# A change to a kernel

A Trainium2 kernel in Tile. Each change is traced through the code before it is run; then its result is given, and at the end why.

## The inputs

From the reference program:

~~~python
kernel_name = 'mk_vit_tower_d2_tok_img256_9cb0e7'
~~~

The reference program's inputs, by name, type and shape:

~~~text
x: float32 [4, 3, 224, 224]
L0_tok_ln1_g: float32 [192]
L0_tok_ln1_b: float32 [192]
L0_tok_W1: float32 [192, 256]
L0_tok_b1: float32 [256]
L0_tok_ln2_g: float32 [256]
L0_tok_ln2_b: float32 [256]
L0_tok_Wp1: float32 [256, 256]
L0_tok_bp1: float32 [256]
L0_tok_lnp_g: float32 [256]
L0_tok_lnp_b: float32 [256]
L0_tok_Wp2: float32 [256, 256]
L0_tok_bp2: float32 [256]
L0_attn_gamma: float32 [256]
L0_attn_beta: float32 [256]
L0_attn_Wq: float32 [256, 256]
L0_attn_Wk: float32 [256, 256]
L0_attn_Wv: float32 [256, 256]
L0_attn_Wg: float32 [256, 256]
L0_attn_bg: float32 [256]
L0_attn_Wo: float32 [256, 256]
L0_attn_bo: float32 [256]
L0_ffn_router_w1: float32 [256, 128]
L0_ffn_router_b1: float32 [128]
L0_ffn_router_w2: float32 [128, 6]
L0_ffn_router_b2: float32 [6]
L0_ffn_expert_w1: float32 [6, 256, 256]
L0_ffn_expert_b1: float32 [6, 256]
L0_ffn_expert_w2: float32 [6, 256, 256]
L0_ffn_expert_b2: float32 [6, 256]
L0_ffn_expert_w3: float32 [6, 256, 256]
L0_ffn_expert_b3: float32 [6, 256]
L1_attn_W_qkv: float32 [256, 768]
L1_attn_b_qkv: float32 [768]
L1_attn_W_out: float32 [256, 256]
L1_attn_b_out: float32 [256]
L1_ffn_sW1: float32 [256, 256]
L1_ffn_sb1: float32 [256]
L1_ffn_sW2: float32 [256, 128]
L1_ffn_sb2: float32 [128]
L1_ffn_sW3: float32 [128, 256]
L1_ffn_sb3: float32 [256]
L1_ffn_eW1: float32 [4, 256, 128]
L1_ffn_eb1: float32 [4, 128]
L1_ffn_eW2: float32 [4, 128, 64]
L1_ffn_eb2: float32 [4, 64]
L1_ffn_eW3: float32 [4, 64, 256]
L1_ffn_eb3: float32 [4, 256]
L1_ffn_gW: float32 [256, 4]
L1_ffn_gb: float32 [4]
~~~

## The kernel

This version passes the check below. Parts that the changes do not touch are left out, as marked.

~~~python
import math
from contextlib import ExitStack
import concourse.bass as bass
import concourse.tile as tile
from concourse import mybir
from concourse.masks import make_identity
from concourse._compat import with_exitstack
F32 = mybir.dt.float32
I32 = mybir.dt.int32
AF = mybir.ActivationFunctionType
ALU = mybir.AluOpType
AX = mybir.AxisListType
P = 128
TT = 112
NI = 4
TPI = 7
NT = NI * TPI
SEQ = TPI * TT
TOK = NI * SEQ
REP = 3
D = 256
PATCH = 8
CH = 3
# ... lines 24 to 26 left out
GT = 4
GN = GT * TT
HALF = SEQ // 2
E0 = 6
E1 = 4
BLK = 256
NBLK = (2 * TOK - E0) // BLK + E0
QMAX = -(-TOK // BLK)
CAP = QMAX * BLK
DUMMY = E0 * CAP
XROWS = DUMMY + BLK
EW = 6 * D + 4
HEADS = 8
CHEAD = D // HEADS
@with_exitstack
def tile_vit_tower(ctx: ExitStack, tc: tile.TileContext, a: dict, out: bass.AP):
    nc = tc.nc
    const = ctx.enter_context(tc.tile_pool(name="const", bufs=1))
    res = ctx.enter_context(tc.tile_pool(name="res", bufs=1))
    small = ctx.enter_context(tc.tile_pool(name="small", bufs=3))
    layer0 = ctx.enter_context(ExitStack())
    wts = layer0.enter_context(tc.tile_pool(name="wts", bufs=1, side="right"))
    psum = ctx.enter_context(tc.tile_pool(name="psum", bufs=7, space=bass.MemoryType.PSUM))
    psum_s = ctx.enter_context(tc.tile_pool(name="psum_s", bufs=1, space=bass.MemoryType.PSUM))
# ... lines 51 to 53 left out
    def copy_out(dst, src):
        turn[0] += 1
        if turn[0] % 2:
            nc.scalar.copy(dst, src)
        else:
            nc.vector.tensor_copy(dst, src)
# ... lines 60 to 67 left out
    eps = const.tile([P, 1], F32, tag="eps", name="eps")
# ... lines 69 to 73 left out
    headmask = const.tile([P, P], F32, tag="headmask", name="headmask")
# ... lines 75 to 78 left out
    rank = {}
    for n in (E0, E1):
        rank[n] = const.tile([P, n], F32, tag=f"rank{n}", name=f"rank{n}")
        for j in range(n):
            nc.vector.memset(rank[n][:, j : j + 1], float(n - j))
    allones = const.tile([TT, TT], F32, tag="allones", name="allones")
    nc.gpsimd.memset(allones, 1.0)
    before = const.tile([TT, TT], F32, tag="before", name="before")
# ... lines 87 to 90 left out
    base0 = const.tile([TT, E0], F32, tag="base0", name="base0")
    for e in range(E0):
        nc.vector.memset(base0[:, e : e + 1], float(CAP * e))
    NQ = QMAX * E0
# ... lines 95 to 109 left out
    pt = ps_tile("ptable")
# ... lines 111 to 113 left out
    rows = {}
    plan = []
    def want(key, src, n, width=P):
        rows[key] = sum(k for _, k, _ in plan)
        plan.append((src, n, width))
    for key, name in (
        ("ln2_g", "L0_tok_ln2_g"), ("ln2_b", "L0_tok_ln2_b"), ("lnp_g", "L0_tok_lnp_g"),
        ("lnp_b", "L0_tok_lnp_b"), ("gamma", "L0_attn_gamma"), ("beta", "L0_attn_beta"),
        ("bg", "L0_attn_bg"), ("router_b1", "L0_ffn_router_b1"), ("sb1", "L1_ffn_sb1"),
        ("sb2", "L1_ffn_sb2"),
    ):
        want(key, a[name].rearrange("(r p) -> r p", p=P), a[name].shape[0] // P)
    want("bv", a["L1_attn_b_qkv"][2 * D : 3 * D].rearrange("(r p) -> r p", p=P), 2)
    want("eb1_0", a["L0_ffn_expert_b1"].rearrange("e (r p) -> (e r) p", p=P), 2 * E0)
    want("eb2_0", a["L0_ffn_expert_b2"].rearrange("e (r p) -> (e r) p", p=P), 2 * E0)
    want("eb1_1", a["L1_ffn_eb1"], E1)
    want("eb2_1", a["L1_ffn_eb2"].rearrange("(r i) k -> r (i k)", i=2), E1 // 2)
    nrows = sum(k for _, k, _ in plan)
    stage = const.tile([nrows, P], F32, tag="stage", name="stage")
    nc.vector.memset(stage, 0.0)
    r0 = 0
    for src, n, width in plan:
        nc.gpsimd.dma_start(out=stage[r0 : r0 + n, :width], in_=src)
        r0 += n
# ... lines 138 to 143 stand in the diff
        nc.gpsimd.dma_start(out=t, in_=src.partition_broadcast(TT))
        return t
    def weight(pool, key, src, p=P, eng=nc.sync):
        k, n = src.shape
        t = pool.tile([p, k // p, n], F32, tag=key, name=key)
        eng.dma_start(out=t, in_=src.rearrange("(c p) n -> p c n", p=p))
# ... lines 150 to 156 stand in the diff
    for b in range(NI):
        for c in range(CH):
            eng = nc.sync if (b * CH + c) % 2 else nc.scalar
            eng.dma_start(
                out=img[b * HP : (b + 1) * HP, c].rearrange("h p w q -> h (p w q)"),
                in_=a["x"][b, c].rearrange("(h p) w -> h (p w)", p=PATCH),
            )
    dram = ctx.enter_context(tc.tile_pool(name="dram", bufs=1, space=bass.MemoryType.DRAM))
    xrows = dram.tile([XROWS, D], F32, tag="xrows", name="xrows")
    yrows = dram.tile([XROWS, D], F32, tag="yrows", name="yrows")
    ln1 = tokp.tile([2, PD], F32, tag="ln1", name="ln1")
    nc.gpsimd.dma_start(out=ln1[:1], in_=a["L0_tok_ln1_g"].unsqueeze(0))
    nc.gpsimd.dma_start(out=ln1[1:], in_=a["L0_tok_ln1_b"].unsqueeze(0))
# ... lines 170 to 174 left out
        nc.sync.dma_start(out=W1[p0 : p0 + f1 - f0, i, :], in_=by_ch[c, s0 : s0 + f1 - f0, :])
    b1 = spread(tokp, "b1", a["L0_tok_b1"])
    Wp1 = weight(tokp, "Wp1", a["L0_tok_Wp1"])
    bp1 = spread(tokp, "bp1", a["L0_tok_bp1"])
    Wp2 = weight(tokp, "Wp2", a["L0_tok_Wp2"])
# ... lines 180 to 200 stand in the diff
        n = min(8, (XROWS - r) // P)
        for rows_ in (xrows, yrows):
            nc.sync.dma_start(
                out=rows_[r : r + n * P, :].rearrange("(p k) d -> p (k d)", k=n),
                in_=nothing[:, : n * D],
            )
    h = res.tile([TT, NT, D], F32, tag="h", name="h")
    wk = res.tile([TT, 2, NT], F32, tag="wk", name="wk")
    pos = res.tile([TT, 2, NT], I32, tag="pos", name="pos")
    def ln_stats(src, n, twice=False):
        st = small.tile([TT, GT, 6], F32, tag="st", name="st")
        mv = small.tile([TT, GT, 2], F32, tag="mv", name="mv")
        for j in range(n):
            nc.vector.bn_stats(st[:, j, :], src(j))
            nc.vector.bn_aggr(mv[:, j, :], st[:, j, :])
# ... lines 216 to 226 left out
    def normalised(src, n, twice=False):
        mv, r = ln_stats(src, n, twice)
        xn = norm[0].tile([TT, GT, D], F32, tag="xn", name="xn")
        for j in range(n):
            nc.vector.tensor_scalar(
                xn[:, j, :], src(j), mv[:, j, 0:1], r[:, j : j + 1], ALU.subtract, ALU.mult
            )
        return xn
    def transposed(xn, n, put):
        for c in range(2):
            pt = ps_tile("pt")
            for j in range(n):
                nc.tensor.transpose(
                    pt[:, j * TT : (j + 1) * TT], xn[:, j, c * P : (c + 1) * P], ident[:TT, :TT]
                )
            put(c, pt[:, : n * TT])
    def mm_t(n, w, wcols, xT, name, chunks=2):
        pm = ps_tile(name)
        for c in range(chunks):
            nc.tensor.matmul(
                pm[: wcols.stop - wcols.start, :n], w[:, c, wcols], xT(c),
                start=(c == 0), stop=(c == chunks - 1),
            )
        return pm[: wcols.stop - wcols.start, :n]
    def mm_rows(tiles, xT, w, name, chunks=2):
        pm = ps_tile(name)[:TT].rearrange("p (t d) -> p t d", t=2)
        for i, t in enumerate(tiles):
            for c in range(chunks):
                nc.tensor.matmul(
                    pm[:, i, :], xT(c, t), w[:, c, :], start=(c == 0), stop=(c == chunks - 1)
                )
        return pm[:, : len(tiles), :]
    def over(vec, n):
        return vec.unsqueeze(1).to_broadcast([TT, n, vec.shape[1]])
    def halves(tiles):
        return [tiles[i : i + 2] for i in range(0, len(tiles), 2)]
    groups = [list(range(g, g + GT)) for g in range(0, NT, GT)]
    def cut(t0, n):
        return slice(t0 * TT, (t0 + n) * TT)
    with tc.tile_pool(name="tokw", bufs=2) as work:
# ... lines 267 to 278 left out
            r = work.tile([TT, GT], F32, tag="pr", name="pr")
# ... lines 280 to 327 left out
        with tc.manual_schedule(engines={mybir.EngineType.DVE, mybir.EngineType.PE}):
# ... lines 329 to 336 left out
                    pc = ps_tile("pc")
# ... lines 338 to 340 left out
        def added(pm_of, dst, bias, stats):
            st = mv = None
            if stats:
                st = small.tile([TT, GT, 6], F32, tag="st", name="st")
                mv = small.tile([TT, GT, 2], F32, tag="mv", name="mv")
            for two in halves(range(GT)):
                pm = pm_of(two)
# ... lines 348 to 357 left out
        def rows_of(y, stats):
            mv, r = stats
            nc.vector.reciprocal(r, r)
            xn = work.tile([TT, GT, D], F32, tag="xn", name="xn")
# ... lines 362 to 367 left out
        def turned_rows(xn, func, g, b):
            xT = work.tile([P, 2, GN], F32, tag=f"xT{g}", name=f"xT{g}")
            def put(c, pt):
                nc.scalar.activation(xT[:, c, :], pt, func, scale=col(g, c), bias=col(b, c))
            transposed(xn, GT, put)
            return xT
        second, third = {}, {}
        for g in range(len(groups) + 2):
# ... lines 376 to 379 left out
            if g < len(groups):
                t0 = groups[g][0]
# ... lines 382 to 386 left out
            if 1 <= g <= len(groups):
                y2 = work.tile([TT, GT, D], F32, tag="y2", name="y2", bufs=1)
                stats2 = added(
                    lambda two: mm_rows(two, lambda c, j: tT[:, c, cut(j, 1)], Wp1, "pwp1"),
                    y2, bp1, True,
                )
            if g < len(groups):
                second[g] = rows_of(y, stats)
            if g >= 2:
                t2 = groups[g - 2][0]
                added(
                    lambda two: mm_rows(two, lambda c, j: sT[:, c, cut(j, 1)], Wp2, "pwp2"),
                    h[:, t2 : t2 + GT, :], bp2, False,
                )
# ... lines 401 to 493 stand in the diff
        def t3(tag, e=E):
            return small.tile([TT, GT, e], F32, tag=f"{tag}{E}", name=tag)[:, :n, :]
        def t2(tag):
            return small.tile([TT, GT], F32, tag=tag, name=tag)[:, :n]
        rk = rank[E][:TT].unsqueeze(1).to_broadcast([TT, n, E])
        m = t2("m")
        nc.vector.tensor_reduce(m, lg, AX.X, ALU.max)
        nc.vector.tensor_tensor(lg, lg, b(m), ALU.subtract)
        p = t3("p")
        nc.scalar.activation(p, lg, AF.Exp)
        z = t2("z")
        nc.vector.tensor_reduce(z, p, AX.X, ALU.add)
        nc.vector.reciprocal(z, z)
        nc.vector.tensor_tensor(p, p, b(z), ALU.mult)
# ... lines 508 to 510 left out
        left = p
        for k in range(2):
            mk = t2(f"mk{k}")
            nc.vector.tensor_reduce(mk, left, AX.X, ALU.max)
            sel = t3(f"sel{k}")
# ... lines 516 to 520 left out
            if k == 0:
                left = t3("left")
                nc.vector.scalar_tensor_tensor(left, sel, -2.0, p, ALU.mult, ALU.add)
        sel = chosen[0]
# ... lines 525 to 527 left out
        nc.vector.reciprocal(z, z)
        w = t3("w", E + 1)
        nc.vector.memset(w[:, :, E : E + 1], 1.0)
        nc.vector.tensor_tensor(w[:, :, :E], ex, b(z), ALU.mult)
        return w
    def weights_t(pool, w, n, E):
        pw = psum_s.tile([P, 512], F32, tag="pss", name="pw")
        for j in range(n):
            nc.tensor.transpose(pw[:E, j * TT : (j + 1) * TT], w[:, j, :E], ident[:TT, :TT])
        wT = pool.tile([8, GN], F32, tag="wT", name="wT")
        nc.vector.tensor_copy(wT[:E, : n * TT], pw[:E, : n * TT])
        return wT[:E]
    def layer_input(pool, t0, n, name):
        xn = normalised(lambda j: h[:, t0 + j, :], n)
# ... lines 542 to 559 stand in the diff
        nc.vector.tensor_reduce(mean, qkw, AX.X, ALU.add)
        nc.vector.tensor_scalar(mean, mean, 1.0 / D, None, ALU.mult)
        nc.vector.tensor_tensor(
            qkw, qkw, mean.unsqueeze(3).to_broadcast([P, 2, 2, D]), ALU.subtract
        )
        qkb = bqkv[:, : 2 * D].rearrange("p (i d) -> p i d", i=2)
        meanb = w1p.tile([TT, 2], F32, tag="meanb", name="meanb")
        nc.vector.tensor_reduce(meanb, qkb, AX.X, ALU.add)
        nc.vector.tensor_scalar(meanb, meanb, 1.0 / D, None, ALU.mult)
        nc.vector.tensor_tensor(
            qkb, qkb, meanb.unsqueeze(2).to_broadcast([TT, 2, D]), ALU.subtract
        )
        WvT = w1p.tile([P, 2, D], F32, tag="WvT", name="WvT")
        pt = ps_tile("pwv").rearrange("p (k i) -> p k i", k=2)
        for k in range(2):
            for c in range(2):
                nc.tensor.transpose(
                    pt[:, k, c * P : (c + 1) * P],
                    Wqkv[:, c, 2 * D + k * P : 2 * D + (k + 1) * P], ident,
                )
        nc.vector.tensor_copy(WvT, pt)
        Wvo = w1p.tile([P, 2, D], F32, tag="Wvo", name="Wvo")
        for c in range(2):
            pw = ps_tile("pwvo")[:, :D]
            for k in range(2):
                nc.tensor.matmul(
                    pw, WvT[:, k, c * P : (c + 1) * P], Wout[:, k, :],
                    start=(k == 0), stop=(k == 1),
                )
            nc.scalar.copy(Wvo[:, c, :], pw)
        bvs = w1p.tile([P, 2, P], F32, tag="bvs", name="bvs")
        for k in range(2):
            nc.vector.tensor_copy(bvs[:, k, :], col("bv", k).to_broadcast([P, P]))
        bvo = w1p.tile([P, D], F32, tag="bvo", name="bvo")
        pw = ps_tile("pbvo")[:, :D]
        for k in range(2):
            nc.tensor.matmul(pw, bvs[:, k, :], Wout[:, k, :], start=(k == 0), stop=(k == 1))
        nc.vector.tensor_copy(bvo, pw)
# ... lines 598 to 735 stand in the diff
        )
        used = small.tile([NQ, 1], F32, tag="used", name="used", bufs=1)
        nc.vector.tensor_tensor(used, pn[:NQ, :1], tcol[:, 0:1], ALU.is_gt)
        pp = psum_s.tile([P, 512], F32, tag="pss", name="pplace")
        nc.tensor.matmul(pp[:NQ, :1], before[:NQ, :NQ], used, start=True, stop=True)
        place = small.tile([NQ, 1], F32, tag="place", name="place", bufs=1)
        nc.vector.tensor_copy(place, pp[:NQ, :1])
        here = small.tile([NQ, NBLK], F32, tag="here", name="here", bufs=1)
        nc.vector.tensor_scalar(here, blk, place, used, ALU.is_equal, ALU.mult)
        pm = psum_s.tile([P, 512], F32, tag="pss", name="pmeta")
        for k in range(3):
            nc.tensor.matmul(
                pm[:1, k * NBLK : (k + 1) * NBLK], tcol[:, k + 1 : k + 2], here,
                start=True, stop=True,
            )
# ... lines 751 to 756 stand in the diff
    eW1 = [weight(fw1, f"eW1_{e}", a["L1_ffn_eW1"][e]) for e in range(E1)]
    eW2 = fw1.tile([P, E1, 64], F32, tag="eW2", name="eW2")
    nc.sync.dma_start(out=eW2, in_=a["L1_ffn_eW2"].rearrange("e k n -> k e n"))
    eW3 = fw1.tile([P, E1 // 2, D], F32, tag="eW3", name="eW3")
    nc.sync.dma_start(out=eW3, in_=a["L1_ffn_eW3"].rearrange("(r i) k n -> (i k) r n", i=2))
    gW = weight(fw1, "gW", a["L1_ffn_gW"])
    gb = spread(fw1, "gb", a["L1_ffn_gb"])
    lastb = fw1.tile([E1 + 1, D], F32, tag="lastb", name="lastb")
    nc.gpsimd.dma_start(out=lastb[:E1], in_=a["L1_ffn_eb3"])
    nc.gpsimd.dma_start(out=lastb[E1 : E1 + 1], in_=a["L1_ffn_sb3"].unsqueeze(0))
    halfsel = fw1.tile([E1, E1 // 2, P], F32, tag="halfsel", name="halfsel")
# ... lines 768 to 775 left out
    lina = linear.enter_context(tc.tile_pool(name="lina", bufs=2, reuse_waits="tile"))
# ... lines 777 to 779 left out
    xTs, qTs, uks, qks, sums, gs, kvos, stats, ys = ({} for _ in range(9))
    def fetch(u):
        if u >= len(units):
            return
        b, j0, n = units[u]
        y = ys[u] = lina.tile([TT, GT, 2, D], F32, tag="ys", name="ys", bufs=3)
        for j in range(n):
            for k in range(2):
                t = b * TPI + j0 + j
                got = nc.gpsimd.indirect_dma_start(
                    out=y[:, j, k, :], out_offset=None, in_=yrows[:, :],
                    in_offset=bass.IndirectOffsetOnAxis(ap=pos[:, k, t : t + 1], axis=0),
                )
                tc.add_to_no_dep_group("fetched", got.ins)
    def stats_one(u, j):
        if u >= len(units) or j >= units[u][2]:
            return
        b, j0, n = units[u]
# ... lines 798 to 803 left out
        if j == 0:
            st = small.tile([TT, GT, 6], F32, tag="st", name="st")
            mv = small.tile([TT, GT, 2], F32, tag="mv", name="mv")
            stats[u] = st, mv
        st, mv = stats[u]
# ... lines 809 to 813 left out
        b, j0, n = units[u]
        t0 = b * TPI + j0
        st, mv = stats.pop(u)
# ... lines 817 to 830 left out
        xT = xTs[u] = lina.tile([P, 2, GN], F32, tag="lxT", name="lxT", bufs=4)
        transposed(xas[u % 4], n, lambda c, pt: copy_out(xT[:, c, : n * TT], pt))
    work = layer0.enter_context(
        tc.tile_pool(name="blocks", bufs=2, side="right", reuse_waits="tile")
# ... lines 835 to 868 left out
        pt = ps_tile("ptb").rearrange("p (c n) -> p c n", c=2)
# ... lines 870 to 874 left out
        xT = inT[i] = work.tile([P, 2, BLK], F32, tag="xTb", name="xTb")
# ... lines 876 to 879 left out
        dst = work.tile([P, 2, BLK], F32, tag=f"hb{k}", name=f"hb{k}")
# ... lines 881 to 896 left out
        pm = ps_tile("pyb").rearrange("p (t d) -> p t d", t=2)
# ... lines 898 to 910 left out
        put = nc.sync.dma_start(
            out=yrows[bass.ds(rowof.pop(i), BLK), :].rearrange("(t p) d -> p t d", p=P), in_=y
        )
        tc.declare_no_dep(put.ins, group="fetched", reason="other rows")
    after = {}
    for u, (b, j0, n) in enumerate(units[:3]):
        last = (b * TPI + j0 + n) * TT
        after[u] = min(NBLK, E0 * -(-last // BLK)) - 1
    assert after[0] < after[1] < after[2] == NBLK - 1
    with tc.manual_schedule(engines={mybir.EngineType.DVE, mybir.EngineType.SP}):
# ... lines 921 to 944 left out
    lin = linear.enter_context(tc.tile_pool(name="lin", bufs=2, reuse_waits="tile"))
    def q_k(u):
        n = units[u][2]
        xT = xTs[u]
        qk = qks[u] = lin.tile([TT, GT, 2 * D], F32, tag="qk", name="qk")
        ss = small.tile([TT, GT, 2], F32, tag="ss", name="ss")
        s4 = small.tile([TT, GT], F32, tag="s4", name="s4")
        junk = lin.tile([TT, D], F32, tag="junk", name="junk", bufs=1)
# ... lines 953 to 970 left out
        b, j0, n = units[u]
# ... lines 972 to 989 left out
        b, j0, n = units[u]
        if j0 == 0:
            acc = sums[b] = lin.tile([TT, 2, D], F32, tag="acc", name="acc")
# ... lines 993 to 1000 left out
        qT = qTs[u] = lin.tile([P, 2, GN], F32, tag="lqT", name="lqT", bufs=3)
        transposed(qks.pop(u), n, lambda c, pt: copy_out(qT[:, c, : n * TT], pt))
    def k_x(b):
        acc = sums.pop(b)
        pn = psum_s.tile([P, 512], F32, tag="pss", name="pn")
# ... lines 1006 to 1029 left out
        pt = ps_tile("pgT").rearrange("p (i c) -> p i c", i=2)
# ... lines 1031 to 1051 left out
        b, j0, n = units[u]
        xT, qT, kvo = xTs.pop(u), qTs.pop(u), kvos[b]
        for two in halves(range(n)):
# ... lines 1055 to 1097 left out
    with tc.tile_pool(name="ffn1", bufs=2) as work:
        norm[0] = work
        nxt = layer_input(work, 0, GT, "xT1")
        for tiles in groups:
            t0 = tiles[0]
            xT = nxt
            pg = psum_s.tile([P, 512], F32, tag="pss", name="pgate")
# ... lines 1105 to 1122 left out
            s2 = work.tile([P, GN], F32, tag="rT", name="s2")
# ... lines 1124 to 1187 left out
~~~

## The check

Each version is built for the chip and then run in the instruction-level simulator with its race detector on. The run must end, and the outputs must be finite and agree with the reference within bounds. A version can fail by a data race, a semaphore race, a deadlock, NaN or inf, wrong values, a read of memory that it has not written, or a refusal by the build. The simulator fills memory that was never written with NaN and refuses most reads of bytes that still belong to an earlier tile. Tile gives a tile its slot at its first write; tiles of one tag take their slots in the order in which the code first writes them, while other ready work may be reordered; a deadlock over slots is found when the kernel is built.

## Change 1, to the kernel above

~~~diff
--- before.py
+++ after.py
@@ -138,6 +138,8 @@
     cols = const.tile([P, nrows], F32, tag="cols", name="cols")
     def col(key, i=0, n=P):
         return cols[:n, rows[key] + i : rows[key] + i + 1]
+    def col2(key):
+        return cols[:, rows[key] : rows[key] + 2]
     def spread(pool, key, src):
         n = src.shape[0]
         t = pool.tile([TT, n], F32, tag=key, name=key)
@@ -150,7 +152,7 @@
         return t
     attention = ctx.enter_context(ExitStack())
     attw = attention.enter_context(tc.tile_pool(name="attw", bufs=1))
-    norm = [attention.enter_context(tc.tile_pool(name="norm", bufs=2))]
+    norm = [None]
     tok = ctx.enter_context(ExitStack())
     tokp = tok.enter_context(tc.tile_pool(name="tok", bufs=1))
     img = tokp.tile([TT, CH, PATCH, HP, PATCH], F32, tag="img", name="img")
@@ -180,21 +182,14 @@
     bp2 = spread(tokp, "bp2", a["L0_tok_bp2"])
     Wk = weight(attw, "Wk", a["L0_attn_Wk"])
     Wv = weight(attw, "Wv", a["L0_attn_Wv"])
+    bo = spread(attw, "bo", a["L0_attn_bo"])
     Wq = weight(attw, "Wq", a["L0_attn_Wq"])
     Wg = weight(attw, "Wg", a["L0_attn_Wg"])
     Wo = weight(attw, "Wo", a["L0_attn_Wo"])
-    bo = spread(attw, "bo", a["L0_attn_bo"])
     rw1 = weight(wts, "rw1", a["L0_ffn_router_w1"])
     rw2 = wts.tile([P, E0], F32, tag="rw2", name="rw2")
     nc.sync.dma_start(out=rw2, in_=a["L0_ffn_router_w2"])
     rb2 = spread(wts, "rb2", a["L0_ffn_router_b2"])
-    ew = wts.tile([P, E0, EW], F32, tag="ew", name="ew")
-    for e in range(E0):
-        for i, name in enumerate(("expert_w1", "expert_w2", "expert_w3")):
-            nc.sync.dma_start(
-                out=ew[:, e, i * 2 * D : (i + 1) * 2 * D].rearrange("p (c n) -> p c n", c=2),
-                in_=a[f"L0_ffn_{name}"][e].rearrange("(c p) n -> p c n", p=P),
-            )
     nothing = tokp.tile([P, 8 * D], F32, tag="nothing", name="nothing")
     nc.gpsimd.memset(nothing, 0.0)
     for r in range(0, XROWS, 8 * P):
@@ -401,93 +396,6 @@
             if 1 <= g <= len(groups):
                 third[g - 1] = rows_of(y2, stats2)
     tok.close()
-    for e in range(E0):
-        for i in (0, 1):
-            b = cols[:, rows[f"eb{i + 1}_0"] + 2 * e :][:, :2]
-            nc.vector.tensor_copy(ew[:, e, 6 * D + 2 * i : 6 * D + 2 * i + 2], b)
-    scale = REP / math.sqrt(CHEAD) / math.sqrt(REP * SEQ)
-    with tc.tile_pool(name="att", bufs=1) as attp:
-        mT = attp.tile([P, 2, TOK], F32, tag="mT", name="mT")
-        kT = attp.tile([P, 2, TOK], F32, tag="kT", name="kT")
-        vT = attp.tile([P, 2, TOK], F32, tag="vT", name="vT")
-        for tiles in groups:
-            t0 = tiles[0]
-            g = cut(t0, GT)
-            xn = normalised(lambda j: h[:, t0 + j, :], GT, twice=True)
-            nc.gpsimd.tensor_tensor(
-                h[:, t0 : t0 + GT, :], h[:, t0 : t0 + GT, :], over(bo, GT), ALU.add
-            )
-            def put(c, pt):
-                nc.vector.tensor_scalar(
-                    mT[:, c, g], pt, col("gamma", c), col("beta", c), ALU.mult, ALU.add
-                )
-            transposed(xn, GT, put)
-            for w, dst in ((Wk, kT), (Wv, vT)):
-                for o in range(2):
-                    copy_out(
-                        dst[:, o, g],
-                        mm_t(GN, w, slice(o * P, (o + 1) * P), lambda c: mT[:, c, g], "pkv"),
-                    )
-        for s in range(NI):
-            sl = slice(s * SEQ, (s + 1) * SEQ)
-            qT = attp.tile([P, 2, SEQ], F32, tag="qT", name="qT", bufs=2)
-            part = small.tile([P, 2, NI], F32, tag="part", name="part")
-            for o in range(2):
-                for i in range(2):
-                    n0 = s * SEQ + i * HALF
-                    pq = mm_t(
-                        HALF, Wq, slice(o * P, (o + 1) * P),
-                        lambda c: mT[:, c, n0 : n0 + HALF], "pq",
-                    )
-                    nc.scalar.copy(qT[:, o, i * HALF : (i + 1) * HALF], pq)
-            for o in range(2):
-                for t in range(NI):
-                    prod = attp.tile([P, SEQ], F32, tag="prod", name="prod", bufs=2)
-                    nc.vector.scalar_tensor_tensor(
-                        prod, qT[:, o, :], 1.0, kT[:, o, t * SEQ : (t + 1) * SEQ],
-                        ALU.mult, ALU.mult, accum_out=part[:, o, t : t + 1],
-                    )
-            pl = psum_s.tile([P, 512], F32, tag="pss", name="pl")
-            nc.tensor.matmul(
-                pl[:, : 2 * NI], headmask, part.rearrange("p o t -> p (o t)"),
-                start=True, stop=True,
-            )
-            plv = pl[:, : 2 * NI].rearrange("p (o t) -> p o t", t=NI)
-            att = small.tile([P, 2, NI], F32, tag="att", name="att")
-            mx = small.tile([P, 2], F32, tag="mx0", name="mx0")
-            nc.vector.tensor_reduce(mx, plv, AX.X, ALU.max)
-            nc.vector.tensor_tensor(
-                att, plv, mx.unsqueeze(2).to_broadcast([P, 2, NI]), ALU.subtract
-            )
-            nc.scalar.activation(att, att, AF.Exp, scale=scale)
-            nc.vector.tensor_reduce(mx, att, AX.X, ALU.add)
-            nc.vector.reciprocal(mx, mx)
-            nc.vector.tensor_tensor(att, att, mx.unsqueeze(2).to_broadcast([P, 2, NI]), ALU.mult)
-            oT = attp.tile([P, 2, SEQ], F32, tag="oT", name="oT", bufs=2)
-            for o in range(2):
-                for i in range(2):
-                    n0 = s * SEQ + i * HALF
-                    pg = mm_t(
-                        HALF, Wg, slice(o * P, (o + 1) * P),
-                        lambda c: mT[:, c, n0 : n0 + HALF], "pg",
-                    )
-                    gate = attp.tile([P, HALF], F32, tag="gate", name="gate", bufs=2)
-                    nc.scalar.activation(gate, pg, AF.Sigmoid, bias=col("bg", o))
-                    acc = oT[:, o, i * HALF : (i + 1) * HALF]
-                    for t in range(NI):
-                        v = vT[:, o, t * SEQ + i * HALF : t * SEQ + (i + 1) * HALF]
-                        if t == 0:
-                            nc.vector.tensor_scalar(acc, v, att[:, o, 0:1], None, ALU.mult)
-                        else:
-                            nc.vector.scalar_tensor_tensor(
-                                acc, v, att[:, o, t : t + 1], acc, ALU.mult, ALU.add
-                            )
-                    nc.vector.tensor_tensor(acc, acc, gate, ALU.mult)
-            for two in halves(range(TPI)):
-                pm = mm_rows(two, lambda c, j: oT[:, c, cut(j, 1)], Wo, "pwo")
-                ht = h[:, s * TPI + two[0] : s * TPI + two[-1] + 1, :]
-                nc.vector.tensor_tensor(ht, pm, ht, ALU.add)
-    attention.close()
     def top2(lg, n, E):
         def b(x):
             return x.unsqueeze(2).to_broadcast([TT, n, E])
@@ -542,18 +450,6 @@
         xT = pool.tile([P, 2, GN], F32, tag="xT", name=name)
         transposed(xn, n, lambda c, pt: copy_out(xT[:, c, : n * TT], pt))
         return xT
-    def add_weighted(pm, two, t0, w, e):
-        for i, j in enumerate(two):
-            ht = h[:, t0 + j, :]
-            nc.vector.scalar_tensor_tensor(
-                ht, pm[:, i, :], w[:, j, e : e + 1], ht, ALU.mult, ALU.add
-            )
-    w1p = ctx.enter_context(tc.tile_pool(name="w1p", bufs=1))
-    fw1 = ctx.enter_context(tc.tile_pool(name="ffn1w", bufs=1))
-    Wqkv = weight(w1p, "Wqkv", a["L1_attn_W_qkv"])
-    bqkv = spread(w1p, "bqkv", a["L1_attn_b_qkv"])
-    Wout = weight(w1p, "Wout", a["L1_attn_W_out"])
-    bout = spread(w1p, "bout", a["L1_attn_b_out"])
     def layer1_weights():
         qkw = Wqkv[:, :, : 2 * D].rearrange("p c (i d) -> p c i d", i=2)
         mean = w1p.tile([P, 2, 2], F32, tag="mean", name="mean")
@@ -598,138 +494,367 @@
         bres = bout
         nc.vector.tensor_tensor(bres, bout, bvo[:TT], ALU.add)
         return Wvo, bvo, bres
+    scale = REP / math.sqrt(CHEAD) / math.sqrt(REP * SEQ)
+    att = attention.enter_context(tc.tile_pool(name="att", bufs=1, reuse_waits="tile"))
+    kT = att.tile([P, 2, TOK], F32, tag="kT", name="kT")
+    mT = att.tile([P, 2, TOK], F32, tag="mT", name="mT")
+    vT = att.tile([P, 2, TOK], F32, tag="vT", name="vT")
+    bgh = small.tile([P, 2], F32, tag="bgh", name="bgh", bufs=1)
+    nc.vector.tensor_scalar(bgh, col2("bg"), 0.5, None, ALU.mult)
+    with tc.tile_pool(name="kv", bufs=2, side="right", reuse_waits="tile") as norm[0]:
+        for tiles in groups:
+            t0 = tiles[0]
+            g = cut(t0, GT)
+            xn = normalised(lambda j: h[:, t0 + j, :], GT, twice=True)
+            def put(c, pt):
+                nc.scalar.activation(
+                    mT[:, c, g], pt, AF.Identity, scale=col("gamma", c), bias=col("beta", c)
+                )
+            transposed(xn, GT, put)
+            for w, dst in ((Wk, kT), (Wv, vT)):
+                for o in range(2):
+                    nc.scalar.copy(
+                        dst[:, o, g],
+                        mm_t(GN, w, slice(o * P, (o + 1) * P), lambda c: mT[:, c, g], "pkv"),
+                    )
+            ht = h[:, t0 : t0 + GT, :]
+            nc.vector.tensor_tensor(ht, ht, over(bo, GT), ALU.add)
+    mid = ExitStack()
+    attr = mid.enter_context(tc.tile_pool(name="attr", bufs=2, side="right", reuse_waits="tile"))
+    route = mid.enter_context(tc.tile_pool(name="route", bufs=1, side="right", reuse_waits="tile"))
+    qTs, gates, atts, oTs, sums, stats0, rows0, turned0, logits0, picked = ({} for _ in range(10))
+    pqs, pgs = {}, {}
+    scatters = []
+    def q_mm(s, o):
+        if s >= NI:
+            return
+        pqs[s, o] = [
+            mm_t(
+                HALF, Wq, slice(o * P, (o + 1) * P),
+                lambda c: mT[:, c, s * SEQ + i * HALF :][:, :HALF], "pq",
+            )
+            for i in range(2)
+        ]
+    def q_copy(s, o):
+        if s >= NI:
+            return
+        if o == 0:
+            qTs[s] = attr.tile([P, 2, SEQ], F32, tag="qT", name="qT")
+        for i, pq in enumerate(pqs.pop((s, o))):
+            nc.scalar.copy(qTs[s][:, o, i * HALF : (i + 1) * HALF], pq)
+    def gate_mm(s, o):
+        pgs[s, o] = [
+            mm_t(
+                HALF, Wg, slice(o * P, (o + 1) * P),
+                lambda c: mT[:, c, s * SEQ + i * HALF :][:, :HALF], "pg",
+            )
+            for i in range(2)
+        ]
+    def gate_act(s, o):
+        gate = gates[s, o] = attr.tile([P, SEQ], F32, tag="gate", name="gate")
+        for i, pg in enumerate(pgs.pop((s, o))):
+            nc.scalar.activation(
+                gate[:, i * HALF : (i + 1) * HALF], pg, AF.Tanh, bias=bgh[:, o : o + 1], scale=0.5
+            )
+    def products(s, o, ts=range(NI)):
+        if s >= NI:
+            return
+        if s not in atts:
+            atts[s] = small.tile([P, 2, NI], F32, tag="part", name="part")
+        for t in ts:
+            prod = attr.tile([P, SEQ], F32, tag="prod", name="prod")
+            nc.vector.scalar_tensor_tensor(
+                prod, qTs[s][:, o, :], 1.0, kT[:, o, t * SEQ : (t + 1) * SEQ],
+                ALU.mult, ALU.mult, accum_out=atts[s][:, o, t : t + 1],
+            )
+    def weights_of_images(s):
+        pl = psum_s.tile([P, 512], F32, tag="pss", name="pl")
+        nc.tensor.matmul(
+            pl[:, : 2 * NI], headmask, atts[s].rearrange("p o t -> p (o t)"),
+            start=True, stop=True,
+        )
+        plv = pl[:, : 2 * NI].rearrange("p (o t) -> p o t", t=NI)
+        w = atts[s] = small.tile([P, 2, NI], F32, tag="att", name="att")
+        mx = small.tile([P, 2], F32, tag="mx0", name="mx0")
+        nc.vector.tensor_reduce(mx, plv, AX.X, ALU.max)
+        nc.vector.tensor_tensor(w, plv, mx.unsqueeze(2).to_broadcast([P, 2, NI]), ALU.subtract)
+        nc.scalar.activation(w, w, AF.Exp, scale=scale)
+        nc.vector.tensor_reduce(mx, w, AX.X, ALU.add)
+        nc.vector.reciprocal(mx, mx)
+        nc.vector.scalar_tensor_tensor(
+            w, w, 0.5, mx.unsqueeze(2).to_broadcast([P, 2, NI]), ALU.mult, ALU.mult
+        )
+    def first_value(s, o, n0, n, eng):
+        if s not in oTs:
+            oTs[s] = attr.tile([P, 2, SEQ], F32, tag="oT", name="oT")
+        acc, v, w = oTs[s][:, o, n0 : n0 + n], vT[:, o, n0 : n0 + n], atts[s][:, o, 0:1]
+        if eng is nc.scalar:
+            nc.scalar.activation(acc, v, AF.Copy, scale=w)
+        else:
+            nc.vector.tensor_scalar(acc, v, w, None, ALU.mult)
+    def values(s, o, n0, n):
+        acc = oTs[s][:, o, n0 : n0 + n]
+        for t in range(1, NI):
+            nc.vector.scalar_tensor_tensor(
+                acc, vT[:, o, t * SEQ + n0 : t * SEQ + n0 + n], atts[s][:, o, t : t + 1], acc,
+                ALU.mult, ALU.add,
+            )
+        nc.vector.scalar_tensor_tensor(
+            acc, gates[s, o][:, n0 : n0 + n], 1.0, acc, ALU.add, ALU.mult
+        )
+    def attended(s, two):
+        if s not in sums:
+            sums[s] = small.tile([TT, TPI], F32, tag="sums", name="sums")
+        pm = mm_rows(two, lambda c, j: oTs[s][:, c, cut(j, 1)], Wo, "pwo")
+        for i, j in enumerate(two):
+            ht = h[:, s * TPI + j, :]
+            nc.vector.scalar_tensor_tensor(
+                ht, pm[:, i, :], 1.0, ht, ALU.mult, ALU.add, accum_out=sums[s][:, j : j + 1]
+            )
+    def squares_of(u):
+        b, j0, n = u
+        nm = small.tile([TT, TPI], F32, tag="nm7", name="nm7")
+        ss = small.tile([TT, TPI], F32, tag="ss7", name="ss7")
+        r = small.tile([TT, TPI], F32, tag="r7", name="r7")
+        nc.vector.tensor_scalar(nm[:, :n], sums[b][:, j0 : j0 + n], -1.0 / D, None, ALU.mult)
+        junk = route.tile([TT, D], F32, tag="junk", name="junk")
+        for j in range(n):
+            nc.scalar.activation(
+                junk, h[:, b * TPI + j0 + j, :], AF.Square, bias=nm[:, j : j + 1],
+                accum_out=ss[:, j : j + 1],
+            )
+        stats0[u] = nm, ss, r
+    def scales_of(u):
+        b, j0, n = u
+        nm, ss, r = stats0[u]
+        nc.scalar.activation(r[:, :n], ss[:, :n], AF.Sqrt, scale=1.0 / D, bias=eps[:TT])
+        nc.vector.reciprocal(r[:, :n], r[:, :n])
+        nc.vector.tensor_tensor(nm[:, :n], nm[:, :n], r[:, :n], ALU.mult)
+    def rows_of_part(u):
+        b, j0, n = u
+        nm, ss, r = stats0.pop(u)
+        if j0 == 0:
+            rows0[b] = route.tile([TT, TPI, D], F32, tag="xn0", name="xn0", bufs=4)
+        for j in range(n):
+            nc.scalar.activation(
+                rows0[b][:, j0 + j, :], h[:, b * TPI + j0 + j, :], AF.Identity,
+                scale=r[:, j : j + 1], bias=nm[:, j : j + 1],
+            )
+    def pieces(u):
+        b, j0, n = u
+        return [(k, min(GT, n - k)) for k in range(0, n, GT)]
+    def turn_part(u):
+        b, j0, n = u
+        xT = turned0[u] = route.tile([P, 2, SEQ], F32, tag="xT0", name="xT0")
+        for k, m in pieces(u):
+            transposed(
+                rows0[b][:, j0 + k : j0 + k + m], m,
+                lambda c, pt: nc.scalar.copy(xT[:, c, cut(k, m)], pt),
+            )
+    def router(u):
+        xT = turned0[u]
+        rT = turned0[u] = route.tile([P, SEQ], F32, tag="rT0", name="rT0")
+        for k, m in pieces(u):
+            nc.scalar.activation(
+                rT[:, cut(k, m)],
+                mm_t(m * TT, rw1, slice(0, P), lambda c: xT[:, c, cut(k, m)], "pr"),
+                AF.Relu, bias=col("router_b1"),
+            )
+    def router_logits(u):
+        b, j0, n = u
+        rT = turned0.pop(u)
+        pr = psum_s.tile([P, 512], F32, tag="pss", name="plg")
+        for j in range(n):
+            nc.tensor.matmul(
+                pr[:TT, j * E0 : (j + 1) * E0], rT[:, cut(j, 1)], rw2, start=True, stop=True
+            )
+        logits0[u] = pr[:TT, : n * E0].rearrange("p (j e) -> p j e", e=E0)
+    running = [None]
+    def choose(u):
+        b, j0, n = u
+        def t7(tag, *shape):
+            return small.tile([TT, *shape], F32, tag=tag, name=tag)
+        def wide(x):
+            return x.unsqueeze(2).to_broadcast([TT, n, E0])
+        rk = rank[E0][:TT].unsqueeze(1).to_broadcast([TT, n, E0])
+        lg = t7("lg7", n, E0)
+        nc.vector.tensor_tensor(lg, logits0.pop(u), over(rb2, n), ALU.add)
+        m = t7("m7", n)
+        nc.vector.tensor_reduce(m, lg, AX.X, ALU.max)
+        nc.vector.tensor_tensor(lg, lg, wide(m), ALU.subtract)
+        p = t7("p7", n, E0)
+        nc.scalar.activation(p, lg, AF.Exp)
+        sel = t7("sel7", 2, n, E0)
+        nc.vector.scalar_tensor_tensor(sel[:, 0], lg, 0.0, rk, ALU.is_equal, ALU.mult)
+        nc.vector.tensor_reduce(m, sel[:, 0], AX.X, ALU.max)
+        nc.vector.tensor_tensor(sel[:, 0], sel[:, 0], wide(m), ALU.is_equal)
+        left = t7("left7", n, E0)
+        nc.vector.scalar_tensor_tensor(left, sel[:, 0], -1e30, lg, ALU.mult, ALU.add)
+        second = t7("second7", n)
+        nc.vector.tensor_reduce(second, left, AX.X, ALU.max)
+        nc.vector.tensor_tensor(sel[:, 1], left, wide(second), ALU.is_equal)
+        nc.vector.tensor_tensor(sel[:, 1], sel[:, 1], rk, ALU.mult)
+        nc.vector.tensor_reduce(m, sel[:, 1], AX.X, ALU.max)
+        nc.vector.tensor_tensor(sel[:, 1], sel[:, 1], wide(m), ALU.is_equal)
+        tiles = t7("tiles7", n + 1, E0)
+        if running[0] is None:
+            nc.vector.memset(tiles[:, 0, :], 0.0)
+        else:
+            nc.vector.tensor_copy(tiles[:, 0, :], running[0])
+        nc.vector.tensor_tensor(tiles[:, 1:, :], sel[:, 0], sel[:, 1], ALU.add)
+        if n == 7:
+            odd = tiles.rearrange("p (k i) e -> p k i e", i=2)
+            nc.vector.tensor_tensor(odd[:, :, 1], odd[:, :, 1], odd[:, :, 0], ALU.add)
+            for k in (0, 4):
+                nc.vector.tensor_tensor(
+                    tiles[:, k + 2 : k + 4], tiles[:, k + 2 : k + 4], over(tiles[:, k + 1], 2),
+                    ALU.add,
+                )
+            nc.vector.tensor_tensor(tiles[:, 4:], tiles[:, 4:], over(tiles[:, 3], 4), ALU.add)
+        else:
+            for j in range(n):
+                nc.vector.tensor_tensor(tiles[:, j + 1], tiles[:, j + 1], tiles[:, j], ALU.add)
+        running[0] = tiles[:, n, :]
+        picked[u] = sel, tiles, p, second
+    def count(u):
+        b, j0, n = u
+        sel, tiles, p, second = picked[u]
+        pc = psum_s.tile([P, 512], F32, tag="pss", name="pcount")
+        out_ = pc[:TT, : n * E0]
+        for k in range(2):
+            nc.tensor.matmul(
+                out_, before, sel[:, k].rearrange("p j e -> p (j e)"), start=(k == 0), stop=False
+            )
+        nc.tensor.matmul(
+            out_, allones, tiles[:, :n, :].rearrange("p j e -> p (j e)"), start=False, stop=True
+        )
+        picked[u] = sel, out_.rearrange("p (j e) -> p j e", e=E0), p, second
+    def send(u):
+        b, j0, n = u
+        t0 = b * TPI + j0
+        sel, before_, p, second = picked[u]
+        at = small.tile([TT, n, E0], F32, tag="at7", name="at7")
+        nc.vector.tensor_tensor(at, before_, over(base0, n), ALU.add)
+        nc.vector.tensor_tensor(
+            sel, sel, at.unsqueeze(1).to_broadcast([TT, 2, n, E0]), ALU.mult
+        )
+        place = small.tile([TT, 2, n], F32, tag="place7", name="place7")
+        nc.vector.tensor_reduce(place, sel, AX.X, ALU.add)
+        nc.vector.tensor_copy(pos[:, :, t0 : t0 + n], place)
+        for j in range(n):
+            for k in range(2):
+                put = nc.gpsimd.indirect_dma_start(
+                    out=xrows[:, :],
+                    out_offset=bass.IndirectOffsetOnAxis(
+                        ap=pos[:, k, t0 + j : t0 + j + 1], axis=0
+                    ),
+                    in_=rows0[b][:, j0 + j, :], in_offset=None,
+                )
+                tc.declare_no_dep(put.ins, group="scatter", reason="distinct rows")
+                tc.add_to_no_dep_group("scatter", put.ins)
+                scatters.append(put.ins.name)
+    def mix(u):
+        b, j0, n = u
+        t0 = b * TPI + j0
+        sel, before_, p, second = picked.pop(u)
+        z = small.tile([TT, n], F32, tag="z7", name="z7")
+        nc.vector.tensor_reduce(z, p, AX.X, ALU.add)
+        nc.vector.reciprocal(z, z)
+        nc.scalar.activation(second, second, AF.Exp)
+        nc.vector.scalar_tensor_tensor(second, second, 1.0, z, ALU.subtract, ALU.mult)
+        nc.scalar.activation(second, second, AF.Exp)
+        first = wk[:, 0, t0 : t0 + n]
+        nc.vector.tensor_scalar(z, second, 1.0, None, ALU.add)
+        nc.vector.reciprocal(first, z)
+        nc.vector.tensor_tensor(wk[:, 1, t0 : t0 + n], second, first, ALU.mult)
+    ENG = mybir.EngineType
+    with tc.manual_schedule(engines={ENG.DVE, ENG.PE, ENG.Activation}):
+        for o in range(2):
+            q_mm(0, o)
+            q_copy(0, o)
+        products(0, 0)
+        for s in range(NI):
+            u = (s - 1, 0, TPI) if s else None
+            last = s == NI - 1
+            gate_mm(s, 0)
+            gate_mm(s, 1)
+            if u:
+                squares_of(u)
+            products(s, 1)
+            gate_act(s, 0)
+            if u:
+                scales_of(u)
+            q_mm(s + 1, 0)
+            weights_of_images(s)
+            cols_ = [(0, GN), (GN, SEQ - GN)] if last else [(0, SEQ)]
+            first_value(s, 0, *cols_[0], nc.vector)
+            first_value(s, 1, *cols_[0], nc.scalar)
+            if u:
+                rows_of_part(u)
+            gate_act(s, 1)
+            q_copy(s + 1, 0)
+            if u:
+                turn_part(u)
+            q_mm(s + 1, 1)
+            if u:
+                router(u)
+            q_copy(s + 1, 1)
+            if u:
+                router_logits(u)
+            for o in range(2):
+                values(s, o, *cols_[0])
+            if u:
+                choose(u)
+            if not last:
+                for k, two in enumerate(halves(range(TPI))):
+                    attended(s, two)
+                    products(s + 1, 0, [k])
+                    if u and k == 0:
+                        count(u)
+                        send(u)
+                if u:
+                    mix(u)
+                continue
+            ua, ub = (s, 0, GT), (s, GT, TPI - GT)
+            for o in range(2):
+                first_value(s, o, *cols_[1], nc.scalar)
+            attended(s, [0, 1])
+            attended(s, [2, 3])
+            count(u)
+            send(u)
+            squares_of(ua)
+            for o in range(2):
+                values(s, o, *cols_[1])
+            scales_of(ua)
+            rows_of_part(ua)
+            attended(s, [4, 5])
+            attended(s, [6])
+    attention.close()
+    w1p = ctx.enter_context(tc.tile_pool(name="w1p", bufs=1, reuse_waits="tile"))
+    Wqkv = weight(w1p, "Wqkv", a["L1_attn_W_qkv"])
+    Wout = weight(w1p, "Wout", a["L1_attn_W_out"])
+    bqkv = spread(w1p, "bqkv", a["L1_attn_b_qkv"])
+    bout = spread(w1p, "bout", a["L1_attn_b_out"])
     meta = w1p.tile([1, 3, NBLK], I32, tag="meta", name="meta")
-    with tc.tile_pool(name="route", bufs=2, reuse_waits="tile") as work:
-        running = None
-        def route_in(b):
-            t0 = b * TPI
-            st = small.tile([TT, TPI, 6], F32, tag="st7", name="st7")
-            mv = small.tile([TT, TPI, 2], F32, tag="mv7", name="mv7")
-            for j in range(TPI):
-                nc.vector.bn_stats(st[:, j, :], h[:, t0 + j, :])
-                nc.vector.bn_aggr(mv[:, j, :], st[:, j, :])
-            r = small.tile([TT, TPI], F32, tag="r7", name="r7")
-            nc.scalar.activation(r, mv[:, :, 1], AF.Sqrt, bias=eps[:TT])
-            nc.vector.reciprocal(r, r)
-            nm = small.tile([TT, TPI], F32, tag="nm7", name="nm7")
-            nc.vector.scalar_tensor_tensor(nm, mv[:, :, 0], -1.0, r, ALU.mult, ALU.mult)
-            xn = work.tile([TT, TPI, D], F32, tag="xn0", name="xn0", bufs=4)
-            for j in range(TPI):
-                nc.scalar.activation(
-                    xn[:, j, :], h[:, t0 + j, :], AF.Identity,
-                    scale=r[:, j : j + 1], bias=nm[:, j : j + 1],
-                )
-            xT = work.tile([P, 2, SEQ], F32, tag="xT0", name="xT0")
-            rT = work.tile([P, SEQ], F32, tag="rT0", name="rT0")
-            for j0, n in ((0, 4), (4, 3)):
-                transposed(
-                    xn[:, j0 : j0 + n], n, lambda c, pt: copy_out(xT[:, c, cut(j0, n)], pt)
-                )
-                nc.scalar.activation(
-                    rT[:, cut(j0, n)],
-                    mm_t(n * TT, rw1, slice(0, P), lambda c: xT[:, c, cut(j0, n)], "pr"),
-                    AF.Relu, bias=col("router_b1"),
-                )
-            pr = psum_s.tile([P, 512], F32, tag="pss", name="plg")
-            for j in range(TPI):
-                nc.tensor.matmul(
-                    pr[:TT, j * E0 : (j + 1) * E0], rT[:, cut(j, 1)], rw2, start=True, stop=True
-                )
-            lg = small.tile([TT, TPI, E0], F32, tag="lg0", name="lg0")
-            nc.vector.tensor_tensor(
-                lg, pr[:TT, : TPI * E0].rearrange("p (j e) -> p j e", e=E0), over(rb2, TPI),
-                ALU.add,
-            )
-            return xn, lg
-        def route_out(b, xn, lg, running):
-            t0 = b * TPI
-            def t7(tag, *shape):
-                return small.tile([TT, *shape], F32, tag=tag, name=tag)
-            def wide(x):
-                return x.unsqueeze(2).to_broadcast([TT, TPI, E0])
-            m = t7("m7", TPI)
-            nc.vector.tensor_reduce(m, lg, AX.X, ALU.max)
-            nc.vector.tensor_tensor(lg, lg, wide(m), ALU.subtract)
-            p = t7("p7", TPI, E0)
-            nc.scalar.activation(p, lg, AF.Exp)
-            nc.vector.tensor_reduce(m, p, AX.X, ALU.add)
-            nc.vector.reciprocal(m, m)
-            nc.vector.tensor_tensor(p, p, wide(m), ALU.mult)
-            top = t7("top7", 2, TPI)
-            sel = t7("sel7", 2, TPI, E0)
-            left = p
-            for k in range(2):
-                nc.vector.tensor_reduce(top[:, k], left, AX.X, ALU.max)
-                nc.vector.tensor_tensor(sel[:, k], left, wide(top[:, k]), ALU.is_equal)
-                nc.vector.tensor_tensor(
-                    sel[:, k], sel[:, k], rank[E0][:TT].unsqueeze(1).to_broadcast([TT, TPI, E0]),
-                    ALU.mult,
-                )
-                nc.vector.tensor_reduce(m, sel[:, k], AX.X, ALU.max)
-                nc.vector.tensor_tensor(sel[:, k], sel[:, k], wide(m), ALU.is_equal)
-                if k == 0:
-                    left = t7("left7", TPI, E0)
-                    nc.vector.scalar_tensor_tensor(
-                        left, sel[:, 0], -2.0, p, ALU.mult, ALU.add
-                    )
-            both = t7("both7", TPI, E0)
-            nc.vector.tensor_tensor(both, sel[:, 0], sel[:, 1], ALU.add)
-            tiles = t7("tiles7", TPI + 1, E0)
-            if running is None:
-                nc.vector.memset(tiles[:, 0, :], 0.0)
-            else:
-                nc.vector.tensor_copy(tiles[:, 0, :], running)
-            for j in range(TPI):
-                nc.vector.tensor_tensor(tiles[:, j + 1, :], tiles[:, j, :], both[:, j, :], ALU.add)
-            pc = psum_s.tile([P, 512], F32, tag="pss", name="pcount")
-            count = pc[:TT, : TPI * E0].rearrange("p (j e) -> p j e", e=E0)
-            nc.tensor.matmul(
-                pc[:TT, : TPI * E0], before, both.rearrange("p j e -> p (j e)"),
-                start=True, stop=False,
-            )
-            nc.tensor.matmul(
-                pc[:TT, : TPI * E0], allones, tiles[:, :TPI, :].rearrange("p j e -> p (j e)"),
-                start=False, stop=True,
-            )
-            at = t7("at7", TPI, E0)
-            nc.vector.tensor_tensor(at, count, over(base0, TPI), ALU.add)
-            nc.vector.tensor_tensor(
-                sel, sel, at.unsqueeze(1).to_broadcast([TT, 2, TPI, E0]), ALU.mult
-            )
-            place = t7("place7", 2, TPI)
-            nc.vector.tensor_reduce(place, sel, AX.X, ALU.add)
-            nc.vector.tensor_copy(pos[:, :, t0 : t0 + TPI], place)
-            for j in range(TPI):
-                for k in range(2):
-                    put = nc.gpsimd.indirect_dma_start(
-                        out=xrows[:, :],
-                        out_offset=bass.IndirectOffsetOnAxis(
-                            ap=pos[:, k, t0 + j : t0 + j + 1], axis=0
-                        ),
-                        in_=xn[:, j, :], in_offset=None,
-                    )
-                    scattered(put)
-            nc.scalar.activation(top, top, AF.Exp)
-            nc.vector.tensor_tensor(m, top[:, 0], top[:, 1], ALU.add)
-            nc.vector.reciprocal(m, m)
-            nc.vector.tensor_tensor(
-                wk[:, :, t0 : t0 + TPI], top, m.unsqueeze(1).to_broadcast([TT, 2, TPI]), ALU.mult
-            )
-            return tiles[:, TPI, :]
-        def scattered(put):
-            tc.declare_no_dep(put.ins, group="scatter", reason="distinct rows")
-            tc.add_to_no_dep_group("scatter", put.ins)
-            scatters.append(put.ins.name)
-        scatters = []
-        parts = {0: route_in(0)}
-        for b in range(NI):
-            if b + 1 < NI:
-                parts[b + 1] = route_in(b + 1)
-            else:
-                Wvo, bvo, bres = layer1_weights()
-            running = route_out(b, *parts.pop(b), running)
+    with tc.manual_schedule(engines={ENG.DVE, ENG.PE, ENG.Activation}):
+        squares_of(ub)
+        turn_part(ua)
+        router(ua)
+        scales_of(ub)
+        rows_of_part(ub)
+        router_logits(ua)
+        choose(ua)
+        count(ua)
+        send(ua)
+        turn_part(ub)
+        router(ub)
+        router_logits(ub)
+        mix(u)
+        choose(ub)
+        count(ub)
+        send(ub)
         often = small.tile([TT, QMAX, E0], F32, tag="often", name="often", bufs=1)
-        nc.vector.tensor_copy(often, running.unsqueeze(1).to_broadcast([TT, QMAX, E0]))
+        nc.vector.tensor_copy(often, running[0].unsqueeze(1).to_broadcast([TT, QMAX, E0]))
         pn = psum_s.tile([P, 512], F32, tag="pss", name="ptotal")
         nc.tensor.matmul(
             pn[:NQ, :1], often.rearrange("p q e -> p (q e)"), ones[:TT], start=True, stop=True
@@ -751,6 +876,24 @@
         nc.vector.tensor_tensor(
             meta, pm[:1, : 3 * NBLK].rearrange("r (k i) -> r k i", k=3), shift, ALU.add
         )
+        mix(ua)
+        mix(ub)
+        Wvo, bvo, bres = layer1_weights()
+    mid.close()
+    ewp = layer0.enter_context(
+        tc.tile_pool(name="ewp", bufs=1, side="right", reuse_waits="tile")
+    )
+    ew = ewp.tile([P, E0, EW], F32, tag="ew", name="ew")
+    for e in range(E0):
+        for i, name in enumerate(("expert_w1", "expert_w2", "expert_w3")):
+            nc.sync.dma_start(
+                out=ew[:, e, i * 2 * D : (i + 1) * 2 * D].rearrange("p (c n) -> p c n", c=2),
+                in_=a[f"L0_ffn_{name}"][e].rearrange("(c p) n -> p c n", p=P),
+            )
+    for i in (0, 1):
+        b = cols[:, rows[f"eb{i + 1}_0"] :][:, : 2 * E0].rearrange("p (e r) -> p e r", r=2)
+        nc.vector.tensor_copy(ew[:, :, 6 * D + 2 * i : 6 * D + 2 * i + 2], b)
+    fw1 = ctx.enter_context(tc.tile_pool(name="ffn1w", bufs=1, reuse_waits="tile"))
     sW1 = weight(fw1, "sW1", a["L1_ffn_sW1"])
     sW2 = weight(fw1, "sW2", a["L1_ffn_sW2"])
     sW3 = weight(fw1, "sW3", a["L1_ffn_sW3"])
~~~

### Trace

1. Hunks in order.
   - `col2` returns two adjacent columns of `cols`. `norm` becomes `[None]`. The `bo` load moves earlier. `ew` leaves `wts`.
   - The old attention, the early `w1p`/`ffn1w` pools and `add_weighted` go.
   - New pools: `att` (left), `kv`, then `attr` and `route` (right). A K/V loop follows.
   - Stage functions use the `ps_tile` PSUM tiles and the single `pss` slot. Two `manual_schedule` blocks fix DVE, PE and Activation order.
   - Routing uses `running`, `picked`, `logits0`, `rows0`, `scatters`.
   - `w1p` opens after `attention.close()`. `ewp` and `ffn1w` open after `mid.close()`.

2. Names first. `with ... as norm[0]` binds the pool that `normalised` reads, and the K/V loop runs inside it. `rows_of` allocates `xn` from `work`, so the printed token stage does not need `norm[0]`. The ffn1 stage sets it again. No printed line calls `add_weighted`; lines 1124 to 1187 are left out. `bg` has 256/128 = 2 rows, so `col2("bg")` covers exactly them.

3. Gate arithmetic. sigmoid(x+b) = 0.5(1 + tanh(0.5x + 0.5b)). `gate_act` uses `scale=0.5` and `bias=bgh`, with `bgh` = 0.5·bg. `weights_of_images` multiplies by 0.5 and `values` computes (gate + 1)·acc. The half appears once. `first_value` and `values` together cover t = 0 to 3 on the same columns.

4. Do products cover every t? `products(0, 0)` runs t 0..3. For s+1 ≥ 1, `halves(range(7))` has four entries, k = 0..3, giving t 0..3. `products(s, 1)` comes at the top of iteration s. Both halves of `part` are written before the `headmask` matmul. At s=3, `q_mm(4, ..)` and `q_copy(4, ..)` return.

5. PSUM live counts, seven `ps_tile` slots by `bufs=7`. Before the loop each pair of pq tiles is copied before the next pair. In iteration s, two `gate_mm` calls hold 4. `gate_act(s,0)` leaves 2, `q_mm(s+1,0)` makes 4, and `gate_act(s,1)` and `q_copy(s+1,0)` leave 0. `turn_part` claims one tile per `transposed` chunk, each followed by its copy. `q_mm(s+1,1)` holds 2 and `router` adds one at a time, so 3. Each `attended` tile is read at once. The highest count at any program point is 4, and every release sits earlier in the fixed order than the claim that needs it. No slot cycle forms.

6. The one `pss` slot. In s=1: `pl` is read by the max and subtract; `plg` is written by `router_logits`, read in `choose`; `pcount` is written by `count`, read by `at7` in `send`; then comes the next `pl`. In s=3: pl, plg(u), pcount(u). In the second block: plg(ua), choose, pcount(ua), send, plg(ub), choose(ub), pcount(ub), send, then ptotal, pplace, pmeta. `mix(u)` between plg(ub) and its reader touches no PSUM. Each tile's last read precedes the next claim.

7. SBUF rotations.
   - `qT`, 2 slots: qT[s+1] is claimed after qT[s-1] has no readers.
   - `gate`, 2 slots: gate(s+1,0) follows `values(s, ..)`. At s=3 the late `values(.., cols_[1])` still reads both gates, and no further gate is claimed.
   - `xn0`, 4 slots: four claims, since ub reuses `rows0[3]`. No scatter source is overwritten.
   - `sums`, 3 slots, 4 claims: sums[3] takes the slot of sums[0], last read by `squares_of` at s=1.
   - `p7`/`second7`, 5 claims in 3 slots: choose(ua) needs mix of image 0 (done at s=1), choose(ub) needs mix of image 1 (s=2). `mix(u)` with u=(2,0,7) is emitted before choose(ub).
   - `xT0` and `rT0`, one slot each: router(ua) and router_logits(ua) precede turn_part(ub) and router(ub).

8. Could ACT wait on DVE while DVE waits on ACT? For s=1 the order is gate_act, sqrt, exp on ACT, then DVE sum, reciprocal and weight, then `first_value(s,1)` on ACT. Each wait points backwards in program order. Here too nothing circular appears.

9. Last image. `cols_` = (0,448), (448,336), total 784 = SEQ. `attended` on tiles 0..3 reads oT columns below 448, which are finished. Tiles 4..6 read 448..784 after the second `values`. `squares_of(ua)` reads sums columns 0..3, written by two `attended` calls. `squares_of(ub)` reads columns 4..6, in the next block after their writes.

10. Statistics. `attended` writes h + pm with its row sum in `sums`. nm = -sum/256, ss = Σ(h-mean)², r = 1/sqrt(ss/256+eps), nm·r becomes the bias. `rows_of_part` gives (h-mean)·r. The bias `bo` was added to h in the K/V loop after `normalised` read h, and `attended` comes later. The sum therefore includes it.

11. Prefix scan, n=7. Tiles 0..7: odd entries add their left neighbour (1,3,5,7). Tiles 2:4 add tile 1 and 6:8 add tile 5. Tiles 4:8 add tile 3. Entry 6 becomes c6+(c5+c4)+(c3+c2+c1+c0), inclusive. With n=4 or 3 the serial loop gives the same. No source range overlaps its destination except element for element. `tiles[:, :n]` holds the exclusive tile counts. `running[0]` after ub is entry 3, the grand total.

12. Selection. After subtraction the maximum is exactly 0, so `is_equal 0.0` times rank ≥ 1 picks one expert. -1e30 removes it. `second` is the next logit. `mix`: (exp(second)-1)/z = p2-p1, its exp is q, and the weights are 1/(1+q) and q/(1+q). These equal the old exp(top) ratio and are finite.

13. Operand rules. The `attended` instruction has one PSUM input and `ht` in SBUF. The `lg` add has one PSUM input. The Trainium skill's PSUM page says a VectorE instruction may take at most one tensor input from PSUM; none here takes two. PSUM is written only by matmuls in fp32; the widest output in the new blocks is 448 columns. All operands start at partition 0, so no two-quadrant input pair appears. Pool only issues DMAs in the new blocks. Scale and bias on ACT are [P,1] operands or plain numbers.

14. Space while `attr` and `route` are open, per partition: h 28672, wk+pos 448, att 3·25088 = 75264, attw 11264, wts about 1100, attr 2·(6272+3136+3136+6272) = 37632, route 1024+28672+6272+3136 = 39104. The sum is about 193.5 kB of about 212,800 bytes. `const` and `small` must fit in about 19 kB. Visible tiles suggest well under that, but parts are left out, so the total cannot be closed.

15. Reused memory. `w1p` loads land where att/attw lived, and `ew` where attr lived. The scatter's no-dep group is called distinct rows of `xrows`; source reads remain accessors of rows0, whose release precedes reuse. The `ew` bias copy views 12 columns as (e r), matching 2·E0 rows, after `cols` exists. Its extent [P,6,2] fits EW = 1540.

16. Weighing. No printed line yields a fault. The riskiest new access is the `ew` load over memory that `attr` held, closed by release of a tile depending on all its accessors. Next is the fixed three-engine order, closed by a PSUM live count of 4 in 7 slots. Remaining doubt lies in the space total and in unseen users of removed names. The forecast is that the version passes.

Verdict before the run: it passes the check (chance of passing: 80 in 100).

### Result

The version passed the check. It also gave the right result on a Trainium2 chip.

## Why change 1 passed

A near version read memory that it had not written, or went out of bounds:

~~~text
RuntimeError: Attempt to read data for sbuf tensor wk_307 (id: 41) accessed memory that's uninitialized
~~~

From that version to this one:

~~~diff
--- before.py
+++ after.py
@@ -877,4 +877,6 @@
             meta, pm[:1, : 3 * NBLK].rearrange("r (k i) -> r k i", k=3), shift, ALU.add
         )
+        mix(ua)
+        mix(ub)
         Wvo, bvo, bres = layer1_weights()
     mid.close()
~~~

The near version broke in the coverage of `wk`. Its tile is `[TT, 2, NT]` with NT = 28, and in the changed code only `mix` writes it, through `wk[:, 0, t0 : t0 + n]` and `wk[:, 1, t0 : t0 + n]`.

Inside the loop, `mix(u)` runs at s = 1 and s = 2, for columns 0 to 6 and 7 to 13. At s = 3 the code skips the `if not last:` branch, which holds the loop's only `mix(u)`. The second block's `mix(u)`, with u = (2, 0, 7), fills 14 to 20. Image 3 was split into `ua` = (3, 0, 4) and `ub` = (3, 4, 3). So `mix(ua)` fills 21 to 24 and `mix(ub)` fills 25 to 27, which makes 28.

The near version lacks exactly `mix(ua)` and `mix(ub)`. Nothing printed then writes columns 21 to 27, and its message names `wk_307` as uninitialized. The reader is likely the later weighting of the expert rows, in lines left out.

The deciding rule comes from the check and the message: bytes must be written before they are read. A tile's written columns do not cover the others. Late placement is safe for `picked`: `p7` and `second7` have three slots, and `choose(ub)`, the fifth claim, takes image 1's slot, so the slots of `ua` and `ub` survive until both calls.

The trace in hindsight. The forecast was right. The recounts agree with step 5, at most 4 live tiles in 7 slots, with steps 6 and 7 on rotation, and with about 193.5 kB in step 14. Steps 7 and 12 treat `mix` for its slots and its formula, yet no step lists which columns of `wk` each call fills, which is where the near version failed; step 16 names the `ew` load as riskiest instead. Step 14 rested on unprinted parts of `const` and `small`; the build settles that the space fits. The pass also settles, for this version, the doubt about unseen users of removed names. The reuse of `attr` memory by `ew` ran in both the simulator and on the chip without a fault.

To carry over. When a per-image stage is turned into a software pipeline and the last image is split, list every call that writes each column of a long-lived tile and check that the drain after the loop completes the range.
